# A change to a kernel

A Trainium2 kernel in raw Bass. Each change is traced through the code before it is run; then its result is given, and at the end why.

## The inputs

The reference program's inputs, by name, type and shape:

~~~text
L0_attn_x: float32 [8, 512, 128]
L0_attn_Wq: float32 [128, 1024]
L0_attn_bq: float32 [1024]
L0_attn_Wk: float32 [128, 64]
L0_attn_bk: float32 [64]
L0_attn_Wv: float32 [128, 64]
L0_attn_bv: float32 [64]
L0_attn_Wo: float32 [1024, 128]
L0_attn_bo: float32 [128]
L0_ffn_gate_w: float32 [128, 8]
L0_ffn_gate_b: float32 [8]
L0_ffn_w1: float32 [8, 128, 128]
L0_ffn_b1: float32 [8, 128]
L0_ffn_w2: float32 [8, 128, 128]
L0_ffn_b2: float32 [8, 128]
L0_ffn_w3: float32 [8, 128, 128]
L0_ffn_b3: float32 [8, 128]
~~~

## The kernel

This version passes the check below. Parts that the changes do not touch are left out, as marked.

~~~python
from contextlib import ExitStack
import concourse.bass as bass
from concourse import mybir
F32 = mybir.dt.float32
F32R = mybir.dt.float32r
ALU = mybir.AluOpType
ACT = mybir.ActivationFunctionType
AX = mybir.AxisListType
P = 128
EPS = 1e-5
def wait(engine, semaphore, value):
    if isinstance(value, int) and value <= 0:
        return
    engine.wait_ge(semaphore, value)
def at(start, count=1):
    return slice(start, start + count) if isinstance(start, int) else bass.ds(start, count)
def macaron_kernel(nc, x, Wq, bq, Wk, bk, Wv, bv, Wo, bo, gate_w, gate_b, w1, b1, w2, b2, w3, b3, out):
    B, S, D = x.shape
    E = gate_w.shape[1]
    DK = Wk.shape[1]
    H = Wq.shape[1] // DK
    TPB = S // P
    NT = B * TPB
    NCH = H * DK // P
    SLOT = 32
    GROUPS = B // TPB
    QUADS = H // TPB
    HPQ = H // QUADS
    PAIRS = HPQ // 2
    UNITS = PAIRS * TPB
    NQ = B * QUADS
    NU = B // 2 * E
    SCALE = float(DK) ** -0.5
    assert D == P and E == 8 and DK == 64 and TPB == 4 and HPQ == 4
    with ExitStack() as ctx:
        def sb(name, shape, dt=F32):
            return ctx.enter_context(nc.sbuf_tensor(name, shape, dt))
        def sem(name):
            return ctx.enter_context(nc.semaphore(name))
        xs = sb("xs", [P, NT, D])
        ident = sb("ident", [P, P])
        ones = sb("ones", [P, P])
        whi = sb("whi", [P, 3, E, P], F32R)
        wlo = sb("wlo", [P, 3, E, P], F32R)
        wqhi = sb("wqhi", [P, H * DK], F32R)
        wqlo = sb("wqlo", [P, H * DK], F32R)
# ... lines 47 to 50 left out
        R_B1, R_B2, R_B3, R_BQ, R_BO, R_BK, ROWS = 0, E, 2 * E, 3 * E, 3 * E + NCH, 3 * E + NCH + 1, 3 * E + NCH + 2
        bcol = sb("bcol", [P, ROWS])
# ... lines 53 to 64 left out
        PU = sb("P_wb", [P, UNITS, 2, S])
# ... lines 66 to 73 left out
        US = sb("sum_picksT", [P, 2, PAIRS, 2, S])
# ... lines 75 to 84 left out
        mask = sb("mask", [P, TPB])
        wd = nc.dram_tensor("wd", [GROUPS, E, TPB, TPB, P], F32, kind="Internal").ap()
        brow = wb1[0:ROWS, 4, 0:P]
        R = sb("R", [P, 3 * E, S], F32R)
        QH, QL = (R[:, TPB * u:TPB * (u + 1), :].rearrange("p (g c) s -> p g c s", g=2) for u in range(2))
        XA = R[:, 2 * TPB:2 * TPB + 2, :]
        KH = R[:, 2 * TPB + 2:2 * TPB + 4, :]
        KL = R[:, 2 * TPB + 4:2 * TPB + 6, :]
        NEG = sb("NEG", [P, P], F32R)
# ... lines 94 to 100 stand in the diff
        zrc = sb("zrc", [HPQ * 16, 2, S // 16])
        zc, rc = zrc[:, 0, :], zrc[:, 1, :]
        rzd = nc.dram_tensor("rzd", [2, 2, PAIRS, S], F32, kind="Internal").ap()
        Vn = t2[:, 0, :].rearrange("p (u j d) -> p u j d", u=2, j=TPB)
# ... lines 105 to 118 left out
        MR = sb("MR", [P, 2, PAIRS, S], F32R)
# ... lines 120 to 128 left out
        ring = [pair("ring0"), pair("ring1"), pair("ring2"), pair("ring3")]
        psS, psP, psO, psX = ([t[:, u, :] for u in range(2)] for t in ring)
        update_banks = psS + psP + psO
# ... lines 132 to 145 left out
        s_stats = sem("token_stats")
# ... lines 147 to 156 left out
        F = [ffn_sems(0), ffn_sems(1)]
# ... lines 158 to 160 left out
        s_axn, s_xt, s_xtd, s_xal = sem("a_xn_done"), sem("a_x_turned"), sem("xaT_ready"), sem("xa_low")
        s_kf, s_kh, s_kl = sem("k_filled"), sem("k_high"), sem("k_low")
        s_vf, s_v = sem("v_filled"), sem("v_ready")
        s_qf, s_qh, s_ql = sem("q_filled"), sem("q_high"), sem("q_low")
        s_s, s_max = sem("scores_for_max"), sem("max_done")
        s_mf, s_mt, s_mrow = sem("max_turned"), sem("max_rounded"), sem("max_row_placed")
        s_st, s_exp = sem("scoresT_done"), sem("exp_done")
        s_ua, s_sf, s_sz = sem("exp_added"), sem("sums_filled"), sem("sums_taken")
        s_pv, s_oz = sem("pv_done"), sem("pair_taken")
        s_zc, s_rc, s_rzd, s_rzb = sem("sums_spread"), sem("reciprocals"), sem("reciprocals_written"), sem("reciprocals_back")
        s_sc = sem("quad_scaled")
        s_op, s_yb, s_yt, s_ya = sem("out_projected"), sem("y_biased"), sem("y_turned"), sem("y_added")
# ... lines 173 to 178 stand in the diff
        block = ctx.enter_context(nc.Block())
        def ring_table():
            uses, drained_by = {}, []
            def use(name, *drains):
                assert name not in uses
                uses[name] = len(drained_by)
                drained_by.append(drains)
            def slot(name):
                return (uses[name] + 1) % len(ring)
            def wait_drained(engine, name):
                if uses[name] >= len(ring):
                    for semaphore, value in drained_by[uses[name] - len(ring)]:
                        engine.wait_ge(semaphore, value)
            return use, slot, wait_drained
        use0, slot0, wait_drained0 = ring_table()
        use, slot, wait_drained = ring_table()
        def order(g):
            todo = []
            for u in range(UNITS):
                if g + 1 < NQ:
                    todo.append(("max", g + 1, u))
                if g >= 0:
                    todo.append(("scores", g, u))
            return todo
        def use_of(what, g, u):
            use((what, g, u), ((s_max if what == "max" else s_exp), UNITS * g + u + 1))
        def misc(b, i):
            todo = []
# ... lines 207 to 225 left out
        def full_steps(g):
# ... lines 227 to 235 left out
                steps.append("first_turns")
            steps += ["turn", "weigh"]
# ... lines 238 to 270 stand in the diff
                    use(("q", g + 2), (s_ql, PAIRS * (g + 3)))
                elif what in ("gate0", "gate1"):
                    k = int(what[-1])
                    use(("gate", g, k), *(EARLY_DRAINS[kind](nb) for kind, nb in EARLY[g, k]))
                elif what == "first_turns":
                    use("first_turns", (F[1]["x_low"], 2))
                elif what == "out":
# ... lines 278 to 283 stand in the diff
        TAIL = {0: [("reciprocals", NQ - 1), ("turn", 2), ("normal", 3)],
                1: [("turn", 3), ("normal", 4)],
                2: [("scale", NQ - 1), ("turn", 4), ("normal", 5)],
                3: [("out", B - 1), ("turn", 5), ("logits", 4), ("normal", 6)],
                4: [("y_back", B - 1), ("turn", 6), ("logits", 5)],
# ... lines 289 to 353 left out
        def expert_pair(f, layer, u):
            return unit_pair(f, f"layer{layer}", u)
        def head_pair(name):
            return ring[slot0(name)]
        def turned_bank(b):
# ... lines 359 to 364 stand in the diff
                sp.dma_start(xs[:, TPB * b:TPB * (b + 1), :], x[b].rearrange("(p j) d -> p j d", p=P)).then_inc(s_x[b], 16)
            def load_split(k):
                src = Wq if k == 3 else (w1, w2, w3)[k].rearrange("e d o -> d e o")
                dst = wraw[k] if k == 3 else wraw[k].rearrange("p (e o) -> p e o", e=E)
                sp.dma_start(dst, src).then_inc(s_w[k], 16)
# ... lines 370 to 372 left out
            sp.wait_ge(s_zero, 1)
            sp.dma_start(gws[:, 0:E], gate_w).then_inc(s_gb, 16)
# ... lines 375 to 385 left out
            def load_wb(f, p, e):
                half = slice(2 * (p % 2), 2 * (p % 2) + 2)
# ... lines 388 to 408 left out
            def late_weights():
                sp.wait_ge(F[1]["wd_written"], 16)
                def first(e):
                    sp.wait_ge(s_pv, UNITS * (NQ - 1) + e + 1)
                    sp.wait_ge(s_ua, (TPB - 1) * (PAIRS * (NQ - 1) + e // TPB) + max(e % TPB, 1))
# ... lines 414 to 418 left out
                first(3)
                send_reciprocals(NQ - 1)
# ... lines 421 to 431 stand in the diff
                    sp.dma_start(MR[DK * par:DK * par + 1, g % 2, :, :].rearrange("o c (j s) -> o (c j) s", j=TPB).bitcast(F32),
                                 mT[UNITS * par:UNITS * (par + 1), :].bitcast(F32)).then_inc(s_mrow, 16)
            def spread_sums(g):
                wait(sp, s_sz, g + 1)
                wait(sp, s_rc, g)
# ... lines 437 to 439 left out
            def send_reciprocals(g):
                wait(sp, s_rc, g + 1)
                sp.dma_start(rzd[g % 2].rearrange("u c (q r) -> (u c q) r", q=16), rc).then_inc(s_rzd, 16)
                wait(sp, s_rzd, 16 * (g + 1))
                wait(sp, s_sc, g - 1)
                for par in range(2):
                    sp.dma_start(rzb[DK * par:DK * (par + 1), g % 2, :, :], rzd[g % 2, par].partition_broadcast(DK)
                                 ).then_inc(s_rzb, 16)
# ... lines 448 to 455 stand in the diff
                    if g == NQ - 2:
                        send_weights(1, 0, GW[1][0]["wT"])
                    if g:
                        spread_sums(g - 1)
                        send_reciprocals(g - 1)
# ... lines 461 to 468 stand in the diff
        def _(pool):
            pool.memset(ident[:, :], 0.0).then_inc(s_id0, 1)
            pool.wait_ge(s_id0, 1)
            pool.affine_select(out=ident[:, :], in_=ident[:, :], compare_op=ALU.not_equal, fill=1.0, base=0,
                               pattern=[[-1, P]], channel_multiplier=1).then_inc(s_id, 1)
            def add_exp(g, c):
                for t in range(1, TPB):
                    pool.wait_ge(s_exp, UNITS * g + TPB * c + t + 1)
                    if t == 1:
                        wait(pool, s_sf, g - 1)
                        first = PU[:, TPB * c, :, :]
                    else:
                        pool.wait_ge(s_ua, (TPB - 1) * (PAIRS * g + c) + t - 1)
                        first = US[:, g % 2, c, :, :]
# ... lines 483 to 489 stand in the diff
                    t[:, k, :, :].rearrange("p e o -> p (e o)") for t in (whi, wlo))
                pool.tensor_tensor(lo, wraw[k], hi.bitcast(F32), ALU.subtract).then_inc(s_wl, 1)
            def x_low(f, b):
                s = F[f]
                pool.wait_ge(s["x_high"], b + 1)
                pool.tensor_tensor(xl[:, b, :], xnT(f, b), xh[:, b, :].bitcast(F32), ALU.subtract).then_inc(s["x_low"], 1)
            def minus_ones():
                pool.memset(NEG[:, :].bitcast(F32), 0.0).then_inc(s_neg, 1)
                for par in range(2):
                    pool.wait_ge(s_neg, par + 1)
                    pool.memset(NEG[DK * par:DK * par + 1, :].bitcast(F32), -1.0).then_inc(s_neg, 1)
# ... lines 501 to 511 left out
            def split2(f, u):
                s = F[f]
                for k in range(2):
                    pool.wait_ge(s["h2_high"], 2 * u + k + 1)
                    pool.tensor_tensor(h2l[:, k, :], t2[:, k, :], h2h[:, k, :].bitcast(F32), ALU.subtract
                                       ).then_inc(s["h2_ready"], 1)
            def units(f):
                for stage, arg in unit_steps(f):
                    if stage == "layer2":
# ... lines 521 to 536 stand in the diff
                    if g % QUADS == 1 and g // QUADS + 1 < B:
                        xa_low(g // QUADS + 1)
            minus_ones()
            head()
            units(0)
# ... lines 542 to 547 stand in the diff
                for _ in range(count):
                    pe.transpose(bank[:, 0:P], ident[:, :], ident[:, :])
            pe.wait_ge(s_id, 1)
            warm(turned_bank(2), 36)
            pe.wait_ge(s_rows, 16 * 7)
            pe.transpose(head_pair("rows")[:, 0, 0:ROWS], brow[:, :], ident[0:ROWS, 0:ROWS]).then_inc(s_bt, 1)
            def product(pair, layer, e, high, low, low_ready=None):
# ... lines 555 to 558 left out
                for k in range(2):
                    if low_ready is not None:
                        pe.wait_ge(*low_ready(k))
                    mm = pe.matmul(pair[:, k, :], whi[:, layer, e, :], low[:, k, :], start=False, stop=True)
# ... lines 563 to 639 left out
            def turn(bank, columns):
                for k in range(TPB):
                    mm = pe.transpose(bank[:, P * k:P * (k + 1)], columns(k), ident[:, :])
# ... lines 643 to 665 left out
            def units(f):
                s = F[f]
                for stage, arg in unit_steps(f):
# ... lines 669 to 674 left out
                    elif stage in UNIT_USES:
# ... lines 676 to 689 left out
                        elif stage == "picks":
                            turn_weights(f, arg, bank[:, 0:P])
                            turn_indicators(bank[:, P:3 * P]).then_inc(s["picks_transposed"], 1)
                            pe.matmul(other[:, 0:NT * E], ones[:, :], wtk[:, :, :, :].rearrange("p g e t -> p (g e t)"),
# ... lines 694 to 700 stand in the diff
                for b in range(B - 2 if f == 0 else B):
                    apply_update(f, b)
# ... lines 703 to 713 stand in the diff
                pe.matmul(bank[:, :], indT[rows, b // TPB, :], VB[rows].rearrange("p j d -> p (j d)"), start=True, stop=True,
                          tile_position=(rows.start, 0)).then_inc(s["update_done"], 1)
            def x_turn(b, bank):
                pe.wait_ge(s_axn, b + 1)
                for j in range(TPB):
                    mm = pe.transpose(bank[:, P * j:P * (j + 1)], xn[:, 0, j, :], ident[:, :])
                mm.then_inc(s_xt, 1)
            def k_proj(b, bank):
                pe.wait_ge(s_xtd, b + 1)
                pe.matmul(bank, wks[:, :], xaT, start=True, stop=True).then_inc(s_kf, 1)
            def v_proj(b, bank):
                for j in range(TPB):
                    mm = pe.matmul(bank[:, DK * j:DK * (j + 1)], xaT[:, P * j:P * (j + 1)], wvs[:, :], start=True, stop=True)
# ... lines 727 to 739 stand in the diff
                c, j = u // TPB, u % TPB
                wait_drained(pe, ("max", g, u))
                if j == 0:
                    pe.wait_ge(s_qh, PAIRS * g + c + 1)
                if u == 0:
                    pe.wait_ge(s_kh, g // QUADS + 1)
                banks = ring[slot(("max", g, u))]
                for par in range(2):
                    rows = slice(DK * par, DK * (par + 1))
                    mm = pe.matmul(banks[:, par, :], QH[rows, g % 2, c, P * j:P * (j + 1)], KH[rows, g // QUADS % 2, :],
                                   start=True, stop=True)
                mm.then_inc(s_s, 1)
            def scores(g, u):
                c, t = u // TPB, u % TPB
                wait_drained(pe, ("scores", g, u))
                if t == 0:
# ... lines 756 to 763 stand in the diff
                both = ((0, upper), (1, lower))
                for par, rows in both:
                    pe.matmul(banks[:, par, :], KH[rows, kv, keys], QH[rows, g % 2, c, :], start=True, stop=False)
                for par, rows in both:
                    pe.matmul(banks[:, par, :], KH[rows, kv, keys], QL[rows, g % 2, c, :], start=False, stop=False)
# ... lines 769 to 775 stand in the diff
                for par in range(2):
                    for c in range(PAIRS):
                        row = SLOT * (PAIRS * par + c)
                        mm = pe.matmul(bank[row:row + SLOT, :], ones[:, 0:SLOT], US[:, g % 2, c, par, :], start=True, stop=True,
                                       tile_position=(0, row))
                mm.then_inc(s_sf, 1)
            def turn_max(g, bank):
                pe.wait_ge(s_max, UNITS * (g + 1))
                pe.transpose(bank[0:2 * UNITS, 0:P], mx[:, :, :].rearrange("p h u -> p (h u)"), ident[:, :]).then_inc(s_mf, 1)
# ... lines 785 to 799 stand in the diff
                if b == 0:
                    pe.wait_ge(s_wo, 16)
                pe.wait_ge(s_sc, QUADS * (b + 1))
                for c in range(NCH):
                    mm = pe.matmul(bank, wos[:, c, :], OT[:, c, :], start=(c == 0), stop=(c == NCH - 1))
                mm.then_inc(s_op, 1)
            def y_back(b, bank, turned=yT):
                pe.wait_ge(s_yb, b + 1)
                for j in range(TPB):
                    mm = pe.transpose(bank[:, P * j:P * (j + 1)], turned[:, P * j:P * (j + 1)], ident[:, :])
                mm.then_inc(s_yt, 1)
            def attention():
                pe.wait_ge(s_wa, 16 * 4)
                apply_update(0, B - 2)
# ... lines 814 to 839 stand in the diff
                    for step in full_steps(g):
                        if step == "q":
                            q_proj(g + 2)
                            if i == 2 and b + 1 < B:
                                v_proj(b + 1, misc_bank(g, "v"))
                        elif step == "turn":
                            wait_drained(pe, ("turn", g))
                            banks = ring[slot(("turn", g))]
# ... lines 848 to 878 left out
        def _(act):
# ... lines 880 to 905 left out
            def root(k):
                act.wait_ge(s_var, k + 1)
                act.activation(std[:, PARTS[k]], mv[:, PARTS[k], 1], ACT.Sqrt, bias=epsb[:, 0:1]).then_inc(s_std, 1)
# ... lines 909 to 1001 left out
            def units(f):
                s = F[f]
                moments_of = {2: 5, 3: 5, 7: 7} if f else {b: 1 for b in range(TPB, B)}
                for stage, arg in unit_steps(f):
# ... lines 1006 to 1029 left out
                    elif stage == "picks":
                        bank = unit_pair(f, stage, arg)[:, 0, :]
                        act.wait_ge(s["picks_transposed"], 3)
                        act.copy(GW[f][1]["wT"], bank[:, 0:P]).then_inc(s["wT_ready"], 1)
# ... lines 1034 to 1041 stand in the diff
            def q_high(g):
                for c in range(PAIRS):
                    act.wait_ge(s_qf, PAIRS * g + c + 1)
# ... lines 1045 to 1057 stand in the diff
                wait(act, s_zc, 16 * HPQ * g)
                act.copy(SZ[:, :], bank).then_inc(s_sz, 1)
# ... lines 1060 to 1097 stand in the diff
                        x_turned(b + 1, misc_bank(g, "x_turn"))
                    if projects(g):
                        y_bias(b - 1, ring[slot(("out", g))][:, 0, :])
                    early_gate(g, 0)
                    if g == NQ - 1:
                        for b2 in range(2):
                            act.wait_ge(F[1]["xn_transposed"], b2 + 1)
                            act.copy(xh[:, b2, :], ring[slot("first_turns")][:, b2, :]).then_inc(F[1]["x_high"], 1)
                    if g:
                        take_sums(g - 1, ring[slot(("turn", g))][:, 0, :])
                    if g == NQ - 1:
# ... lines 1109 to 1116 stand in the diff
                        root(6)
                        exp_again()
                    for b2 in EARLY_NORMALS.get(g, ()):
# ... lines 1120 to 1126 left out
                    take_pair(g, 1)
                    early_gate(g, 1)
            head()
            units(0)
# ... lines 1131 to 1136 stand in the diff
                ins = dve.memset(t[tuple(slice(None) for _ in t.shape)], 0.0)
            ins.then_inc(s_zero, 1)
            dve.memset(ones[:, :], 1.0)
# ... lines 1140 to 1143 left out
            def ln_link(ins):
                ln_count[0] += 1
                ins.then_inc(s_ln, 1)
                dve.wait_ge(s_ln, ln_count[0])
            def tile_stats(b):
                for j in range(TPB):
                    ins = dve.bn_stats(stats[:, at(TPB * b + j), :].rearrange("p o k -> p (o k)"),
                                       xs[:, at(TPB * b + j), :].rearrange("p o d -> p (o d)"))
                return ins
            def moments(k):
                for t in range(PARTS[k].start, PARTS[k].stop):
                    ins = dve.bn_aggr(mv[:, t, :], stats[:, t, :])
# ... lines 1156 to 1170 left out
            def invert(k):
                dve.wait_ge(s_std, k + 1)
                t = PARTS[k]
                ln_link(dve.reciprocal(rstd[:, t], std[:, t]))
                if k >= 2:
                    dve.scalar_tensor_tensor(out=nmr[:, t], in0=mean[:, t], scalar=-1.0, in1=rstd[:, t], op0=ALU.mult, op1=ALU.mult
                                             ).then_inc(s_nmr, 1)
# ... lines 1178 to 1213 left out
                dve.tensor_tensor(bcol[:, R_B2:R_B2 + E], bcol[:, R_B2:R_B2 + E], head_pair("rows")[:, 1, 0:E], ALU.add
                                  ).then_inc(s_b2, 1)
# ... lines 1216 to 1329 left out
            def update(f):
                s = F[f]
                dve.wait_ge(s["l3_drained"], NU + 1)
                dve.tensor_reduce(vv[:, :], vacc[:, :, :], AX.X, ALU.add).then_inc(s["v_chain"], 1)
# ... lines 1334 to 1336 left out
                dve.scalar_tensor_tensor(out=vrep, in0=vv[:, :].unsqueeze(1).to_broadcast(tiles), scalar=0.5,
                                         in1=hv[:, :].unsqueeze(1).to_broadcast(tiles), op0=ALU.mult, op1=ALU.add).then_inc(s["v_ready"], 1)
                dve.wait_ge(s["v_transposed"], 1)
                dve.wait_ge(s_mask, 1)
# ... lines 1341 to 1350 stand in the diff
                                         in1=KH[:, b % 2, :].bitcast(F32), op0=ALU.add, op1=ALU.subtract).then_inc(s_kl, 1)
            def v_bias(b, bank):
                dve.wait_ge(s_vf, b + 1)
                dve.tensor_tensor(Vn[:, b % 2], bank[:, 0:TPB * DK].rearrange("p (j d) -> p j d", j=TPB),
                                  bvb[:, :].unsqueeze(1).to_broadcast([P, TPB, DK]), ALU.add).then_inc(s_v, 1)
            def q_low(g):
                for c in range(PAIRS):
                    dve.wait_ge(s_qh, PAIRS * g + c + 1)
                    k = R_BQ + PAIRS * (g % QUADS) + c
                    dve.scalar_tensor_tensor(out=QL[:, g % 2, c, :], in0=ring[slot(("q", g))][:, c, :], scalar=bcol[:, k:k + 1],
                                             in1=QH[:, g % 2, c, :].bitcast(F32), op0=ALU.add, op1=ALU.subtract
# ... lines 1362 to 1375 stand in the diff
                wait(dve, s_rzd, 16 * g)
                dve.reciprocal(rc, zc).then_inc(s_rc, 1)
            def scale(g):
                i = g % QUADS
                dve.wait_ge(s_rzb, 32 * (g + 1))
                dve.wait_ge(s_oz, PAIRS * (g + 1))
                if i == 0:
                    wait(dve, s_op, g // QUADS)
                dve.tensor_tensor(OT[:, PAIRS * i:PAIRS * (i + 1), :], OZ[:, g % 2, :, :], rzb[:, g % 2, :, :], ALU.mult
                                  ).then_inc(s_sc, 1)
            def add_y(b, bank):
                dve.wait_ge(s_yt, b + 1)
                xb = xs[:, TPB * b:TPB * (b + 1), :]
                dve.tensor_tensor(xb, xb, bank.rearrange("p (j d) -> p j d", j=TPB), ALU.add).then_inc(s_ya, 1)
            def take_y(b, bank):
                add_y(b, bank)
                dve.wait_ge(s_ya, b + 1)
                ins = tile_stats(b)
                if b in (TPB - 1, B - 2):
                    ins.then_inc(s_stats, 1)
            def attention():
                dve.wait_ge(F[0]["x_updated"], 1)
                tile_stats(0).then_inc(s_stats, 1)
                dve.wait_ge(s_stats, 4)
# ... lines 1400 to 1442 stand in the diff
                    if g == CHOICE0:
                        choose_first(1, ring[slot(("gate", g, 0))])
                    if g == NQ - 1:
                        take_y(b - 1, misc_bank(g, "y_back"))
                        for b2 in range(2):
                            dve.wait_ge(F[1]["x_high"], b2 + 1)
                            dve.tensor_tensor(xl[:, b2, :], ring[slot("first_turns")][:, b2, :], xh[:, b2, :].bitcast(F32),
                                              ALU.subtract).then_inc(F[1]["x_low"], 1)
                    if g >= 2:
                        scale(g - 2)
                    if g == MOMENTS4:
                        dve.wait_ge(s_stats, 7)
# ... lines 1455 to 1495 left out
~~~

## The check

Each version is built for the chip and then run in the instruction-level simulator with its race detector on. The run must end, and the outputs must be finite and agree with the reference within bounds. A version can fail by a data race, a semaphore race, a deadlock, NaN or inf, wrong values, a read of memory that it has not written, or a refusal by the build. The simulator fills memory that was never written with NaN and refuses most reads of bytes that still belong to an earlier tile.

## Change 1, to the kernel above

~~~diff
--- before.py
+++ after.py
@@ -94,7 +94,11 @@
         mT = sb("mT", [P, P], F32R)
         vrep = mT[:, :].bitcast(F32).rearrange("p (t e) -> p t e", e=E)
         mx = sb("mx", [P, 2, UNITS])
-        mx0 = sb("mx0", [P, PAIRS, 2, TPB])
+        mx0 = PU[:, UNITS - 1, 1, 0:2 * P]
+        mx0_unit = mx0.rearrange("p (c h x j e) -> p c h x j e", c=PAIRS, h=2, x=2, j=TPB)
+        NEG4 = R[:, 3 * E - 1, 0:P]
+        def q_whole(g):
+            return PU[:, TPB - 1 if g else UNITS - 2, :, :]
         OT = sb("OT_xnT", [P, NCH, S])
         OZ = sb("OZ", [P, 2, PAIRS, S])
         SZ = sb("SZ", [P, S])
@@ -173,6 +177,7 @@
         s_out = sem("out_written")
         s_mask = sem("mask_ready")
         s_neg = sem("minus_ones_placed")
+        s_xah, s_neg4, s_qc = sem("xa_high"), sem("all_minus_ones_placed"), sem("first_q_copied")
         s_nmr = sem("shift_ready")
         s_en, s_et, s_ex = sem("early_xn_done"), sem("early_x_turned"), sem("early_xnT_ready")
         s_u, s_uc = sem("update_added"), sem("update_copied")
@@ -238,33 +243,40 @@
             if (g, 1) in EARLY:
                 steps.append("gate1")
             return steps
-        MISC_DRAINS = {"x_turn": lambda b: (s_xtd, b + 1), "k": lambda b: (s_kl, b + 1),
+        MISC_DRAINS = {"x_turn": lambda b: (s_xah, b + 1), "k": lambda b: (s_kl, b + 1),
                        "v": lambda b: (s_v, b + 1), "y_back": lambda b: (s_ya, b + 1)}
         def first_order():
-            return ([("q", 0, 0)] + [("max", 0, u) for u in range(TPB)] + [("q", 1, 0), ("max", 0, TPB), ("half", 0, 0)] +
-                    [("max", 0, u) for u in range(TPB + 1, UNITS)])
-        def quad_order(g):
-            todo = order(g)
-            if g == 0:
-                todo.insert(2, ("half", 0, 1))
+            todo = [("q", 0, 0), ("max", 0, 0)] + [("max", 0, u) for u in range(1, TPB)]
+            todo += [("q", 1, 0), ("max", 0, TPB), ("half", 0, 0)]
+            for u in range(TPB - 1):
+                todo += [("scores", 0, u), ("max", 0, TPB + 1 + u)]
+            todo += [("scores", 0, TPB - 1), ("half", 0, 1), ("v", 0, 0)]
+            for u in range(TPB):
+                todo += [("max", 1, u), ("scores", 0, TPB + u)]
+            todo += [("max", 1, TPB), ("weigh", 0, 0), ("max", 1, TPB + 1), ("max", 1, TPB + 2), ("weigh", 0, 1), ("weigh", 0, 2),
+                     ("max", 1, TPB + 3), ("weigh", 0, 3), ("turn", 0, 0), ("q", 2, 0)]
             return todo
+        def use_turn(g):
+            use(("turn", g), *([(s_sz, g)] if g else []), *([(s_mt, g + 3)] if g + 1 < NQ else []))
         for what, g, u in first_order():
             if what == "q":
-                use(("q", g), (s_ql, PAIRS * (g + 1)))
+                use(("q", g), (s_qc if g < 2 else s_ql, PAIRS * (g + 1)))
             elif what == "half":
-                use(("half", u), (s_mt, u + 1))
-            else:
+                use(("half", u), (s_mt, u + 1), *([(s_v, 1)] if u else []))
+            elif what == "turn":
+                use_turn(0)
+            elif what == "weigh" and u == 0:
+                use(("weigh", 0, 0), (s_oz, 1))
+            elif what in ("max", "scores"):
                 use_of(what, g, u)
-        for g in range(NQ):
-            for what, of, u in quad_order(g):
-                if what == "half":
-                    use(("half", u), (s_mt, u + 1))
-                else:
-                    use_of(what, of, u)
+        use(("weigh", 0, 1), (s_oz, PAIRS))
+        for g in range(1, NQ):
+            for what, of, u in order(g):
+                use_of(what, of, u)
             b, i = g // QUADS, g % QUADS
             for what in full_steps(g):
                 if what == "turn":
-                    use(("turn", g), *([(s_sz, g)] if g else []), *([(s_mt, g + 3)] if g + 1 < NQ else []))
+                    use_turn(g)
                 elif what == "weigh":
                     use(("weigh", g), (s_oz, PAIRS * (g + 1)))
                 elif what == "q":
@@ -278,6 +290,8 @@
                     use(("out", g), (s_yb, b))
                 else:
                     use(("misc", g), *(MISC_DRAINS[kind](nb) for kind, nb in misc(b, i)))
+        def weigh_bank(g, c):
+            return ring[slot(("weigh", g, c) if g == 0 else ("weigh", g))][:, c, :]
         def misc_bank(g, kind):
             k = [what for what, _ in misc(g // QUADS, g % QUADS)].index(kind)
             return ring[slot(("misc", g))][:, k, :]
@@ -359,6 +373,11 @@
             return head_pair(("turns", b - b % 2))[:, b % 2, :]
         PARTS = [slice(0, 2 * TPB), slice(2 * TPB, NT // 2), slice(NT // 2, NT), slice(0, TPB), slice(TPB, 3 * TPB), slice(3 * TPB, NT), slice(0, NT // 2),
                  slice(NT // 2, NT - TPB), slice(NT - TPB, NT)]
+        BY_POOL = ((1, 2, 3, 4), (1, 4))
+        def by_dve(f):
+            return [b for b in range(B) if b not in BY_POOL[f]]
+        def copied(f, b):
+            return len(BY_POOL[0]) * f + BY_POOL[f].index(b) + 1
         @block.sync
         def _(sp):
             def load_x(b):
@@ -421,11 +440,6 @@
                 for e in range(TPB, E):
                     first(e)
                 later_weights(1)
-            def place_half(c):
-                wait(sp, s_mt, c + 1)
-                for par in range(2):
-                    sp.dma_start(MR[DK * par:DK * par + 1, 0, c, :].rearrange("o (j s) -> o j s", j=TPB).bitcast(F32),
-                                 mT[TPB * par:TPB * (par + 1), :].bitcast(F32)).then_inc(s_mrow, 16)
             def place_max_row(g):
                 wait(sp, s_mt, g + 2)
                 for par in range(2):
@@ -448,8 +462,6 @@
             def attention():
                 sp.wait_ge(s_wl, 4)
                 sp.dma_start(wos[:, :, :], Wo.rearrange("(c p) n -> p c n", p=P)).then_inc(s_wo, 16)
-                for c in range(PAIRS):
-                    place_half(c)
                 for g in range(NQ):
                     if g + 1 < NQ:
                         place_max_row(g + 1)
@@ -461,8 +473,11 @@
             weights_out()
             attention()
             late_weights()
-            for b in range(B):
-                sp.wait_ge(F[1]["x_updated"], b + 1)
+            for b in (0, 2, 3, 1, 5, 6, 4, 7):
+                if b in BY_POOL[1]:
+                    sp.wait_ge(s_u, len(BY_POOL[0]) + BY_POOL[1].index(b) + 1)
+                else:
+                    sp.wait_ge(F[1]["x_updated"], by_dve(1).index(b) + 1)
                 sp.dma_start(out[b].rearrange("(p j) d -> p j d", p=P), xs[:, TPB * b:TPB * (b + 1), :]).then_inc(s_out, 16)
             sp.wait_ge(s_out, 16 * B)
         @block.gpsimd
@@ -483,7 +498,14 @@
                     pool.tensor_tensor(US[:, g % 2, c, :, :], first, PU[:, TPB * c + t, :, :], ALU.add).then_inc(s_ua, 1)
             def xa_low(b):
                 pool.wait_ge(s_xtd, b + 1)
+                pool.wait_ge(s_xah, b + 1)
                 pool.tensor_tensor(XA[:, 1, :], xaT, XA[:, 0, :].bitcast(F32), ALU.subtract).then_inc(s_xal, 1)
+            def q_rest(g):
+                for c in range(PAIRS):
+                    pool.wait_ge(s_qc, PAIRS * g + c + 1)
+                    pool.wait_ge(s_qh, PAIRS * g + c + 1)
+                    pool.tensor_tensor(QL[:, g % 2, c, :], q_whole(g)[:, c, :], QH[:, g % 2, c, :].bitcast(F32), ALU.subtract
+                                       ).then_inc(s_ql, 1)
             def weight_low(k):
                 pool.wait_ge(s_wh, k + 1)
                 hi, lo = (wqhi[:, :], wqlo[:, :]) if k == 3 else (
@@ -521,16 +543,18 @@
                         split2(f, arg)
                     elif stage == "turn":
                         x_low(f, arg)
-            def add_update(b):
-                pool.wait_ge(s_uc, b)
+            def add_update(f, b):
+                pool.wait_ge(s_uc, copied(f, b))
                 xb = xs[:, TPB * b:TPB * (b + 1), :].rearrange("p j d -> p (j d)")
                 pool.tensor_tensor(xb, xb, wb1[:, b - 1, :], ALU.add).then_inc(s_u, 1)
             def attention():
-                for b in range(1, TPB - 1):
-                    add_update(b)
+                for b in BY_POOL[0][:2]:
+                    add_update(0, b)
                 xa_low(0)
-                for b in range(TPB - 1, B):
-                    add_update(b)
+                for b in BY_POOL[0][2:]:
+                    add_update(0, b)
+                for g in range(2):
+                    q_rest(g)
                 for g in range(NQ):
                     for c in range(PAIRS):
                         add_exp(g, c)
@@ -542,6 +566,8 @@
             weight_low(3)
             attention()
             units(1)
+            for b in BY_POOL[1]:
+                add_update(1, b)
         @block.tensor
         def _(pe):
             def warm(bank, count):
@@ -694,7 +720,7 @@
                                       start=True, stop=True).then_inc(s["picks_transposed"], 1)
             def update(f):
                 s = F[f]
-                warm(expert_pair(f, 2, NU - 1)[:, 0, :], 24)
+                warm(expert_pair(f, 2, NU - 1)[:, 0, :], 14 if f else 10)
                 pe.wait_ge(s["v_ready"], 1)
                 pe.transpose(psX[0][:, 0:P], vrep[:, :, :].rearrange("p t e -> p (t e)"), ident[:, :]).then_inc(s["v_transposed"], 1)
                 pe.wait_ge(s["VB_ready"], 1)
@@ -703,11 +729,10 @@
             def apply_update(f, b):
                 s = F[f]
                 bank = update_banks[b % len(update_banks)]
-                if f == 0 and b >= len(update_banks):
+                if b >= len(update_banks):
                     pe.wait_ge(s["x_updated"], 1)
-                    wait(pe, s_uc, b - len(update_banks))
-                elif f == 1:
-                    wait(pe, s["x_updated"], b + 1 - len(update_banks))
+                    if b > len(update_banks):
+                        pe.wait_ge(s_uc, copied(f, b - len(update_banks)))
                 if b == 0:
                     pe.wait_ge(s["ind_taken"], 1)
                 rows = slice(SLOT * (b % TPB), SLOT * (b % TPB + 1))
@@ -727,13 +752,14 @@
                 mm.then_inc(s_vf, 1)
             def q_proj(g):
                 wait_drained(pe, ("q", g))
-                pe.wait_ge(s_xal, g // QUADS + 1)
+                pe.wait_ge(s_xah, g // QUADS + 1)
                 for c in range(PAIRS):
                     bank = ring[slot(("q", g))][:, c, :]
                     cols = slice(P * (PAIRS * (g % QUADS) + c), P * (PAIRS * (g % QUADS) + c + 1))
                     pe.matmul(bank, wqhi[:, cols], XA[:, 0, :], start=True, stop=False)
-                    pe.matmul(bank, wqhi[:, cols], XA[:, 1, :], start=False, stop=False)
-                    pe.matmul(bank, wqlo[:, cols], XA[:, 0, :], start=False, stop=True).then_inc(s_qf, 1)
+                    pe.matmul(bank, wqlo[:, cols], XA[:, 0, :], start=False, stop=False)
+                    pe.wait_ge(s_xal, g // QUADS + 1)
+                    pe.matmul(bank, wqhi[:, cols], XA[:, 1, :], start=False, stop=True).then_inc(s_qf, 1)
             def halves(of, u):
                 return of[0:DK, u], of[DK:2 * DK, u]
             def scores_for_max(g, u):
@@ -756,8 +782,13 @@
                     pe.wait_ge(s_ql, PAIRS * g + c + 1)
                 if u == 0:
                     pe.wait_ge(s_kl, g // QUADS + 1)
-                if t == 0:
-                    pe.wait_ge(s_mrow, 32 * (g + 2) if g else 32 * (c + 1))
+                if t == 0 and g:
+                    pe.wait_ge(s_mrow, 32 * g)
+                elif t == 0:
+                    pe.wait_ge(s_mt, c + 1)
+                if g == 0 and u == 0:
+                    pe.wait_ge(s_neg4, 1)
+                less = NEG if g else NEG4
                 banks = ring[slot(("scores", g, u))]
                 kv, keys = g // QUADS % 2, slice(P * t, P * (t + 1))
                 upper, lower = (slice(DK * par, DK * (par + 1)) for par in range(2))
@@ -769,7 +800,7 @@
                 for par, rows in both:
                     pe.matmul(banks[:, par, :], KL[rows, kv, keys], QH[rows, g % 2, c, :], start=False, stop=False)
                 for par, rows in both:
-                    mm = pe.matmul(banks[:, par, :], NEG[rows, :], MR[rows, g % 2, c, :], start=False, stop=True)
+                    mm = pe.matmul(banks[:, par, :], less[rows, :], MR[rows, g % 2, c, :], start=False, stop=True)
                 mm.then_inc(s_st, 1)
             def sums(g, bank):
                 pe.wait_ge(s_ua, (TPB - 1) * PAIRS * (g + 1))
@@ -785,15 +816,14 @@
             def turn_half(c):
                 wait_drained(pe, ("half", c))
                 pe.wait_ge(s_max, TPB * (c + 1))
-                pe.transpose(ring[slot(("half", c))][0:2 * TPB, 1, 0:P], mx0[:, c, :, :].rearrange("p h j -> p (h j)"), ident[:, :]
-                             ).then_inc(s_mf, 1)
+                pe.transpose(ring[slot(("half", c))][:, 1, 0:P], mx0[:, P * c:P * (c + 1)], ident[:, :]).then_inc(s_mf, 1)
             def weigh(g, c, t):
                 if t == 0:
                     pe.wait_ge(s_v, g // QUADS + 1)
                 pe.wait_ge(s_exp, UNITS * g + TPB * c + t + 1)
                 for row in range(0, P, SLOT):
                     par, d = row // DK, row % DK
-                    mm = pe.matmul(ring[slot(("weigh", g))][row:row + SLOT, c, :], Vn[:, g // QUADS % 2, t, d:d + SLOT],
+                    mm = pe.matmul(weigh_bank(g, c)[row:row + SLOT, :], Vn[:, g // QUADS % 2, t, d:d + SLOT],
                                    PU[:, TPB * c + t, par, :], start=(t == 0), stop=(t == TPB - 1), tile_position=(0, row))
                 mm.then_inc(s_pv, 1)
             def out_proj(b, bank):
@@ -814,26 +844,42 @@
                 apply_update(0, B - 1)
                 warm(psX[1], 16)
                 x_turn(0, psX[1])
+                warm(psX[0], 5)
                 k_proj(0, psX[0])
-                v_proj(0, psX[1])
                 pe.wait_ge(s_wl, 4)
-                pe.wait_ge(s_uc, 3)
-                pe.wait_ge(s_uc, B - 1)
-                pe.wait_ge(s_kl, 1)
-                pe.wait_ge(s_v, 1)
+                pe.wait_ge(s_uc, copied(0, 3))
                 for what, g, u in first_order():
                     if what == "q":
                         q_proj(g)
                     elif what == "half":
                         turn_half(u)
+                    elif what == "v":
+                        v_proj(0, ring[slot(("half", 1))][:, 0, :])
+                    elif what == "scores":
+                        scores(g, u)
+                    elif what == "weigh":
+                        if u == 0:
+                            wait_drained(pe, ("weigh", 0, 0))
+                        weigh(0, 0, u)
+                    elif what == "turn":
+                        wait_drained(pe, ("turn", 0))
+                        turn_max(1, ring[slot(("turn", 0))][:, 1, :])
                     else:
+                        if (g, u) == (0, 0):
+                            pe.wait_ge(s_uc, copied(0, 4))
+                            pe.wait_ge(F[0]["x_updated"], by_dve(0).index(5) + 1)
+                        elif (g, u) == (0, 1):
+                            pe.wait_ge(s_kl, 1)
+                        elif (g, u) == (0, 2):
+                            pe.wait_ge(F[0]["x_updated"], by_dve(0).index(B - 1) + 1)
                         scores_for_max(g, u)
-                for g in range(NQ):
+                wait_drained(pe, ("weigh", 0, 1))
+                for t in range(TPB):
+                    weigh(0, 1, t)
+                for g in range(1, NQ):
                     b, i = g // QUADS, g % QUADS
-                    for what, of, u in quad_order(g):
-                        if what == "half":
-                            turn_half(u)
-                        elif what == "max":
+                    for what, of, u in order(g):
+                        if what == "max":
                             scores_for_max(of, u)
                         else:
                             scores(of, u)
@@ -1034,8 +1080,8 @@
                         act.copy(indT.rearrange("p g t -> p (g t)"), bank[:, P:3 * P]).then_inc(s["ind_taken"], 1)
             def x_turned(b, bank):
                 act.wait_ge(s_xt, b + 1)
-                act.copy(XA[:, 0, :], bank)
                 act.copy(xaT, bank).then_inc(s_xtd, 1)
+                act.copy(XA[:, 0, :], bank).then_inc(s_xah, 1)
             def k_high(b, bank):
                 act.wait_ge(s_kf, b + 1)
                 act.activation(KH[:, b % 2, :], bank, ACT.Identity, bias=bcol[:, R_BK:R_BK + 1]).then_inc(s_kh, 1)
@@ -1045,13 +1091,20 @@
                     k = R_BQ + PAIRS * (g % QUADS) + c
                     act.activation(QH[:, g % 2, c, :], ring[slot(("q", g))][:, c, :], ACT.Identity, bias=bcol[:, k:k + 1]
                                    ).then_inc(s_qh, 1)
+            def copy_q(g):
+                for c in range(PAIRS):
+                    k = R_BQ + PAIRS * (g % QUADS) + c
+                    act.activation(q_whole(g)[:, c, :], ring[slot(("q", g))][:, c, :], ACT.Identity, bias=bcol[:, k:k + 1]
+                                   ).then_inc(s_qc, 1)
             def exponent(g, u):
                 act.wait_ge(s_st, UNITS * g + u + 1)
                 if g:
                     act.wait_ge(s_pv, UNITS * (g - 1) + u + 1)
                     act.wait_ge(s_ua, (TPB - 1) * (PAIRS * (g - 1) + u // TPB) + max(u % TPB, 1))
                 elif u == UNITS // 2:
-                    act.wait_ge(s_u, B - 1)
+                    act.wait_ge(s_u, len(BY_POOL[0]))
+                elif u == TPB - 1:
+                    act.wait_ge(s_ql, 2 * PAIRS)
                 act.activation(PU[:, u, :, :], ring[slot(("scores", g, u))][:, :, :], ACT.Exp, scale=SCALE).then_inc(s_exp, 1)
             def take_sums(g, bank):
                 act.wait_ge(s_sf, g + 1)
@@ -1060,38 +1113,40 @@
             def take_pair(g, c):
                 act.wait_ge(s_pv, UNITS * g + TPB * (c + 1))
                 wait(act, s_sc, g - 1)
-                act.copy(OZ[:, g % 2, c, :], ring[slot(("weigh", g))][:, c, :]).then_inc(s_oz, 1)
+                act.copy(OZ[:, g % 2, c, :], weigh_bank(g, c)).then_inc(s_oz, 1)
             def y_bias(b, bank, turned=yT):
                 act.wait_ge(s_op, b + 1)
                 if b == B - 1:
                     act.wait_ge(s_zc, 16 * HPQ * NQ)
                 act.activation(turned, bank, ACT.Identity, bias=bcol[:, R_BO:R_BO + 1]).then_inc(s_yb, 1)
-            def copy_update(b):
-                act.wait_ge(F[0]["update_done"], b + 1)
+            def copy_update(f, b):
+                act.wait_ge(F[f]["update_done"], b + 1)
                 act.copy(wb1[:, b - 1, :], update_banks[b % len(update_banks)][:, :]).then_inc(s_uc, 1)
             def attention():
                 act.activation(gst[:, 1, 3:4], epsb[:, 0:1], ACT.Sqrt)
-                copy_update(1)
+                copy_update(0, 1)
+                act.activation(NEG4, ones[:, :], ACT.Identity, scale=-1.0).then_inc(s_neg4, 1)
                 root(3)
-                copy_update(2)
+                copy_update(0, 2)
                 attention_normal(0)
-                for b in range(3, B - 3):
-                    copy_update(b)
+                copy_update(0, 3)
                 x_turned(0, psX[1])
-                copy_update(B - 3)
-                copy_update(B - 2)
+                root(4)
+                copy_update(0, 4)
                 k_high(0, psX[0])
-                copy_update(B - 1)
                 q_high(0)
-                root(4)
+                copy_q(0)
+                q_high(1)
+                copy_q(1)
                 exp_again()
-                q_high(1)
                 for g in range(NQ):
                     b, i = g // QUADS, g % QUADS
                     for u in range(UNITS):
                         exponent(g, u)
                     if i == 2 and b + 1 < B:
                         k_high(b + 1, misc_bank(g, "k"))
+                    if g == 0:
+                        take_pair(0, 0)
                     if g + 2 < NQ:
                         q_high(g + 2)
                     if i == 1 and b + 1 < B:
@@ -1109,8 +1164,9 @@
                         root(7)
                     if i == 0 and b + 1 < B:
                         attention_normal(b + 1)
-                    take_pair(g, 0)
-                    if g == 1:
+                    if g:
+                        take_pair(g, 0)
+                    if g == 2:
                         root(5)
                         exp_again()
                     elif g == MOMENTS4:
@@ -1131,6 +1187,8 @@
             weight_high(3)
             attention()
             units(1)
+            for b in BY_POOL[1]:
+                copy_update(1, b)
         @block.vector
         def _(dve):
             for t in (gws, gbc, vacc):
@@ -1341,10 +1399,12 @@
                 whole = [P, TPB, D]
                 dve.tensor_tensor(VB, psX[0][:, 0:P].unsqueeze(1).to_broadcast(whole), mask[:, :].unsqueeze(2).to_broadcast(whole),
                                   ALU.mult).then_inc(s["VB_ready"], 1)
-                for b in range(1 if f == 0 else B):
-                    dve.wait_ge(s["update_done"], b + 1)
-                    xb = xs[:, TPB * b:TPB * (b + 1), :].rearrange("p j d -> p (j d)")
-                    dve.tensor_tensor(xb, xb, update_banks[b % len(update_banks)][:, :], ALU.add).then_inc(s["x_updated"], 1)
+                for b in by_dve(f)[:1 if f == 0 else B]:
+                    add_update(f, b)
+            def add_update(f, b):
+                dve.wait_ge(F[f]["update_done"], b + 1)
+                xb = xs[:, TPB * b:TPB * (b + 1), :].rearrange("p j d -> p (j d)")
+                dve.tensor_tensor(xb, xb, update_banks[b % len(update_banks)][:, :], ALU.add).then_inc(F[f]["x_updated"], 1)
             def k_low(b, bank):
                 dve.wait_ge(s_kh, b + 1)
                 dve.scalar_tensor_tensor(out=KL[:, b % 2, :], in0=bank, scalar=bcol[:, R_BK:R_BK + 1],
@@ -1362,14 +1422,16 @@
                                              ).then_inc(s_ql, 1)
             def row_max(g, u):
                 dve.wait_ge(s_s, UNITS * g + u + 1)
-                dve.tensor_reduce(mx[:, :, u] if g else mx0[:, u // TPB, :, u % TPB], ring[slot(("max", g, u))][:, :, :], AX.X, ALU.max).then_inc(s_max, 1)
+                dve.tensor_reduce(mx[:, :, u] if g else mx0_unit[:, u // TPB, :, 0, u % TPB, 0], ring[slot(("max", g, u))][:, :, :], AX.X, ALU.max).then_inc(s_max, 1)
             def half_turned(c):
                 dve.wait_ge(s_mf, c + 1)
-                wait(dve, s_mrow, 32 * c)
-                dve.tensor_copy(mT[0:2 * TPB, :], ring[slot(("half", c))][0:2 * TPB, 1, 0:P]).then_inc(s_mt, 1)
+                blocks = [P, TPB, P]
+                dve.tensor_tensor(MR[:, 0, c, :].rearrange("p (j s) -> p j s", j=TPB),
+                                  ring[slot(("half", c))][:, 1, 0:P].unsqueeze(1).to_broadcast(blocks),
+                                  mask[:, :].unsqueeze(2).to_broadcast(blocks), ALU.mult).then_inc(s_mt, 1)
             def max_turned(g, bank):
                 dve.wait_ge(s_mf, g + 2)
-                wait(dve, s_mrow, 32 * (g + 1))
+                wait(dve, s_mrow, 32 * (g - 1))
                 dve.tensor_copy(mT[0:2 * UNITS, :], bank[0:2 * UNITS, 0:P]).then_inc(s_mt, 1)
             def reciprocals(g):
                 dve.wait_ge(s_zc, 16 * HPQ * (g + 1))
@@ -1400,43 +1462,48 @@
                 moments(3)
                 invert(3)
                 def updated_stats(b):
-                    dve.wait_ge(s_u, b)
+                    if b in BY_POOL[0]:
+                        dve.wait_ge(s_u, copied(0, b))
+                    else:
+                        dve.wait_ge(F[0]["x_updated"], by_dve(0).index(b) + 1)
                     return tile_stats(b)
-                for b in range(1, TPB - 1):
-                    ins = updated_stats(b)
-                ins.then_inc(s_stats, 1)
-                k_low(0, psX[0])
-                v_bias(0, psX[1])
+                dve.memset(mx0, 0.0)
+                updated_stats(1)
+                add_update(0, 5)
+                add_update(0, 6)
+                updated_stats(2).then_inc(s_stats, 1)
                 dve.wait_ge(s_stats, 5)
                 moments(4)
-                q_low(0)
+                add_update(0, 7)
+                invert(4)
+                k_low(0, psX[0])
                 for what, g, u in first_order():
                     if what == "max":
                         row_max(g, u)
                     elif what == "half":
                         half_turned(u)
-                    elif g == 1:
-                        q_low(1)
-                half_turned(1)
+                    elif what == "v":
+                        v_bias(0, ring[slot(("half", 1))][:, 0, :])
                 for g in range(NQ):
                     b, i = g // QUADS, g % QUADS
-                    if g + 1 < NQ:
+                    if g and g + 1 < NQ:
                         for u in range(UNITS):
                             row_max(g + 1, u)
+                    elif g == 0:
+                        max_turned(1, ring[slot(("turn", 0))][:, 1, :])
                     if i == 2 and b + 1 < B:
                         k_low(b + 1, misc_bank(g, "k"))
                     if g + 2 < NQ:
                         q_low(g + 2)
                     if i == 2 and b + 1 < B:
                         v_bias(b + 1, misc_bank(g, "v"))
-                    if g + 1 < NQ:
+                    if g and g + 1 < NQ:
                         max_turned(g + 1, ring[slot(("turn", g))][:, 1, :])
-                    if g == 0:
-                        invert(4)
+                    if g == 1:
                         for b2 in range(TPB - 1, B):
                             ins = updated_stats(b2)
                         ins.then_inc(s_stats, 1)
-                    elif g == 1:
+                    elif g == 2:
                         dve.wait_ge(s_stats, 6)
                         moments(5)
                         invert(5)
~~~

### Trace

1. The hunks in order:
   - `mx0` becomes `PU[:, 7, 1, 0:256]`. `NEG4 = R[:, 23, 0:128]` is new, and `q_whole(0)`, `q_whole(1)` are PU units 6 and 3.
   - Semaphores `s_xah`, `s_neg4`, `s_qc` are added.
   - The ring table interleaves quads 0 and 1 in `first_order`, and `weigh(0)` splits into two uses.
   - `BY_POOL`, `by_dve` and `copied` share the updates between engines.
   - SP drops `place_half` and reorders the output.
   - Pool gains `q_rest` and f=1 adds.
   - PE changes `warm` counts, update waits, `q_proj` order, `less`, `turn_half` and the attention prologue.
   - ACT gains `copy_q`, `NEG4` and f=1 copies, and moves `take_pair(0,0)`.
   - DVE takes updates 5, 6, 7, multiplies by `mask` in `half_turned`, and moves statistics by one quad.

2. Update banks. `update_banks` holds six: psS 0/1, psP 0/1, psO 0/1. For f=0, b=6 reuses psS[0] after `x_updated` >= 1, and b=7 reuses psS[1] after `s_uc` >= copied(0,1)=1. For f=1, b=6 waits `x_updated` >= 1. b=7 waits `s_uc` >= 5, which is `copy_update(1,1)`, and that needs only `update_done` >= 2. No cycle arises.

3. Output counts. `s_u` ends at 4 for f=0, and `add_update(1,1)` and `(1,4)` make 5 and 6. SP waits 4+0+1 and 4+1+1. `by_dve(1)` = [0,2,3,5,6,7], so b=7 waits `x_updated` 6. Each wait names the right add.

4. Ring slots, (index+1)%4:
   - q0 index 0 slot 1; max00 slot 2; max01 slot 3; max02 slot 0; max03 slot 1; q1 index 5 slot 2; max04 slot 3; half0 slot 0.
   - Indices 8 to 14: sc00, max05, sc01, max06, sc02, max07, sc03. Index 15 is half1, slot 0.
   - Indices 16 to 23 alternate max1u and sc0(4+u). Then max14 is 24, weigh00 25 (slot 2), max15 26, max16 27, max17 28, turn0 29 (slot 2), q2 30 (slot 3), weigh01 31 (slot 0).

   The first four uses have no table drain. q0 takes psP, whose updates 2 and 3 are covered by `s_uc` >= 3. max00 takes psO after `s_uc` >= 4 and `x_updated` >= 2. max01 takes psX: `s_kl` >= 1 covers psX[0], and `s_xah` >= 1 in `q_proj` covers psX[1]. max02 takes psS after `x_updated` >= 4. All are covered.

5. Table drains, middle and last. max03 waits `s_qc` >= 2, and `q_high(0)` precedes `copy_q(0)` on strict-FIFO ACT. sc05 (19) waits half1's `s_mt` >= 2 and `s_v` >= 1, covering the V product in bank 0 of that pair. turn0 waits `s_oz` >= 1. Quad 1's first scores (33) wait `s_mt` >= 3, index 34 waits `s_ql` >= 6, and index 35 waits `s_oz` >= 2. PE issues in this same order. `half_turned(1)` reads bank 1 while PE writes bank 0, so no bank is shared.

6. Can the prologue deadlock? DVE needs `s_u` >= 1, `update_done` 6 and 7, then `s_u` >= 2. ACT supplies copies 1 and 2 around `root(3)`, which DVE's `moments(3)` has already fed. `root(4)` needs `moments(4)`, which needs only statistics 1 and 2. `invert(4)` then needs `root(4)`, which sits behind `x_turned(0)`; PE reaches `x_turn(0)` after update 7, whose wait is `s_uc` >= 1. `k_low(0)` precedes `row_max`, and PE's (0,1) waits for it after q0 and max00. It closes without a cycle.

7. Later in quad 0, `q_high(1)` needs q1, which needs max03 (`s_qc` 2) and `s_max` 1. Pool's `q_rest(1)` needs `s_qc` 4, not any exponent. ACT runs exponents 0 to 7, then `take_pair(0,0)` at `s_pv` 4. PE reaches those weighs after `s_exp` 8 and `s_max` 13, and row_max(1,u) on DVE waits for nothing from `take_pair`. Then `turn0` runs, and `max_turned(1)` follows. No cycle.

8. Is `s_ql` a semaphore race, since Pool makes increments 1 to 4 and DVE the rest? DVE's `q_low(2)` waits `s_qh` >= 5, set by ACT after exponent(0,3), which did `act.wait_ge(s_ql, 2 * PAIRS)`. All Pool increments come first, so the suspicion falls. The same chain protects QH[:, 0] from being overwritten while `q_rest(0)` reads it.

9. PU overlays. PU[3] is overwritten by exponent 3 and PU[6] by exponent 6, both after `s_ql` >= 4. Exponent(0,7) overwrites `mx0` after `s_st` >= 8, which follows `turn_half(1)` on in-order PE. The definition of `wb1` is left out. The wait at `u == UNITS // 2` on `s_u` points to it starting at PU[4]. Copies b=1..4 then use slabs 0 to 3, PU[4] and PU[5], clear of PU[6] and of slab 7. Exponent 4 waits `s_u` >= 4.

10. Are the new maxima placed right? Columns are (h x j e), so a maximum goes to row 64h+8j after the transpose. `mask`, as used for VB with rows (t e), should be one where (row//8)%4 == j. Here that gives j. Its building lines are left out. The other rows are zero by `dve.memset(mx0, 0.0)`. MR then holds the maximum of block j in row 64h+8j and columns of block j, and 64 rows of -1 in `NEG4` sum it once. For quad 2, `NEG` has zeros outside rows 0 and 64, and the stale rows 8, 16, 24 of MR are finite. Values agree.

11. Row counts without `place_half`: `s_mt` is 1, 2, then 3 for quad 1. `place_max_row(1)` waits 3 and gives `s_mrow` 32. Scores wait 32*g, and `max_turned(g)` waits 32*(g-1). Quad 2's placement waits `s_mt` 4, after PE has passed all quad-0 scores. No count is stale.

12. `NEG4` at R slot 23: QH, QL, XA, KH and KL end at slot 13. ACT writes it after `update_done` >= 2, when PE has finished the FFN matmuls, and PE waits `s_neg4`. Where VB lives is left out; nothing printed places it in R. Writing -1 by ACT into F32R from `ones` is legal, as is the PSUM broadcast into DVE with `mask` from SBUF, a single PSUM operand.

13. `q_proj` waits `s_xah`, then `s_xal` before the low product, inside one accumulation group with one start. `x_turned` writes `xaT` first; `xa_low` waits for both copies. The x_turn drain is now `s_xah`, the last reader. Sound.

14. Statistics: g==1 covers b=3..7, with `s_u` 3 and 4 and `x_updated` 2, 3, 4. g==2 runs `moments(5)` while ACT's `root(5)` is also at g==2, before anything there needs part 5. `s_stats` reaches 6 as before. At g==2 ACT's prior `take_sums(1)` needs only PE and SP, so the pair meets.

15. Weighing: no fault was found. The riskiest access is `copy_q` writing PU[3] and PU[6] under later exponents, closed by `act.wait_ge(s_ql, 2 * PAIRS)`. The residual risk lies in unprinted aliases of `wb1`, VB and R. The forecast is that the version passes.

Verdict before the run: it passes the check (chance of passing: 80 in 100).

### Result

The version deadlocked.

~~~text
DeadlockException: Deadlock detected!
simulate(): machine quiescent with 47 timeline(s) still parked — deadlock:
  core 0 I-10112: parked on SemWait { wait: SyncWait { sync_type: semaphore, id: 237, ant_name: Some("quad_scaled"), wait_mode: sem_ge_imm, wait_value: Some(1), wait_reg: None }, receive_overhead_ns: 8 }
  core 0 I-12618: parked on SemWait { wait: SyncWait { sync_type: semaphore, id: 127, ant_name: Some("std_ready"), wait_mode: sem_ge_imm, wait_value: Some(6), wait_reg: None }, receive_overhead_ns: 7 }
  core 0 I-164: parked on SemWait { wait: SyncWait { sync_type: semaphore, id: 234, ant_name: Some("reciprocals"), wait_mode: sem_ge_imm, wait_value: Some(2), wait_reg: None }, receive_overhead_ns: 0 }
  core 0 I-3436: parked on SemWait { wait: SyncWait { sync_type: semaphore, id: 232, ant_name: Some("pair_taken"), wait_mode: sem_ge_imm, wait_value: Some(6), wait_reg: None }, receive_overhead_ns: 29 }
[cut]
~~~

## Trying a fix

The message, cut after four waits, shows a cycle. ACT waits `quad_scaled` >= 1: in `take_pair(2, 0)`, `wait(act, s_sc, g - 1)`. DVE waits `std_ready` >= 6: `invert(5)`, which needs `root(5)`. ACT reaches `root(5)` only after `take_pair(2, 0)`; DVE reaches `scale(0)`, the first `s_sc` increment, only after `invert(5)`. SP's `reciprocals` >= 2 and PE's `pair_taken` >= 6 are downstream. Moving part 5 from `g == 1` to `g == 2` set it off: at quad 1 `take_pair` waits for `s_sc` >= 0, which `wait` skips. Step 14 overlooked this wait. A repair must put `root(5)` ahead of `take_pair(2, 0)`, or `scale(0)` ahead of `invert(5)`; the ACT move leaves DVE's order alone. `MOMENTS4` needs no such move: there DVE scales first.

~~~diff
--- before.py
+++ after.py
@@ -1165,10 +1165,10 @@
                     if i == 0 and b + 1 < B:
                         attention_normal(b + 1)
-                    if g:
-                        take_pair(g, 0)
                     if g == 2:
                         root(5)
                         exp_again()
-                    elif g == MOMENTS4:
+                    if g:
+                        take_pair(g, 0)
+                    if g == MOMENTS4:
                         root(6)
                         exp_again()
~~~

DVE was already past `moments(5)` when it parked, so `root(5)` should run at once and free `invert(5)`, then `scale(0)` and `take_pair(2, 0)`. No count changes. Splitting the `elif` matters only if the unprinted `MOMENTS4` were 2, which its wait for `s_stats` >= 7 makes unlikely. The larger risk is a later race or wrong value in the rest of the change, above all in the unprinted aliases of PU and R, which the deadlock may have hidden. Chance of passing: 80 in 100.

The patched version passed the check.

The run confirms that moving `root(5)` ahead of `take_pair(2, 0)` cures the deadlock in the simulator; the patched version was not run on a chip. Part 5 stays at quad 2. DVE's call of `reciprocals` is left out, but with DVE parked in `invert(5)` and SP still short of the second `s_rc` increment, that increment must come after `invert(5)`. Splitting the `elif` was not tested alone.

## Why change 1 failed

The deciding rule comes from the code: each engine's stream meets its waits in order, and each increment of the cycle stands behind the wait for the other. Before the change, `root(5)` and `invert(5)` met in quad 1, where the `s_sc` wait is skipped. The Trainium skill's page on debugging hangs lists an unsatisfiable set of semaphore waits as a cause, so a chip would hang too (not run).

The trace in hindsight. Step 14 went wrong: "ACT's prior `take_sums(1)` needs only PE and SP, so the pair meets." It took one earlier ACT call as the whole prefix of `root(5)` and assumed that nothing else there depended on DVE. The printed hunk shows `if g: take_pair(g, 0)` directly before `if g == 2: root(5)`; setting g=2 in its waits gives the cycle.

Step 7 closed its circular-wait question for quad 0 only, where `take_pair(0, 0)` has no `s_sc` wait to meet. Step 15 then named unprinted aliases as the residual risk, though the fault lay in printed lines. The patched version passed with those aliases as they were.

To carry over. When a change moves a producer and its consumer to another loop trip on two engines, re-evaluate at the new trip every wait ahead of each. A wait such as `wait(act, s_sc, g - 1)` is skipped at g=1 and real at g=2, and its increment may stand behind the moved consumer.
